# A change to a kernel

A Trainium2 kernel in raw Bass. Each change is traced through the code before it is run; then its result is given, and at the end why.

## The inputs

From the reference program:

~~~python
kernel_name = 'mk_flamingo_gated_d1_seqx_r4_7e94e8'
~~~

The reference program's inputs, by name, type and shape:

~~~text
x: float32 [4, 512, 512]
ctx_1024: float32 [4, 512, 256]
g_xattn: float32 [1]
g_ffn: float32 [1]
L0_xattn_Wq: float32 [128, 256]
L0_xattn_bq: float32 [128]
L0_xattn_Wk: float32 [128, 256]
L0_xattn_bk: float32 [128]
L0_ffn_gate_w: float32 [1408, 512]
L0_ffn_up_w: float32 [1408, 512]
L0_ffn_down_w: float32 [512, 1408]
L0_ffn_gate_s: float32 [1408]
L0_ffn_up_s: float32 [1408]
L0_ffn_down_s: float32 [512]
~~~

## The kernel

This version passes the check below.

~~~python
import concourse.bass as bass
from concourse import mybir
from concourse.alu_op_type import AluOpType as ALU
from contextlib import ExitStack
P = 128
B, S, C, D, F = 4, 512, 256, 128, 1408
T = S // P
CT = C // P
NU = F // P
NP = 3 * T
EPS = 1e-5
HI, LO = 0, 1
Q, K = 0, 1
GATE, UP, DOWN = 0, 1, 2
W3 = 3
WARM_UP = 10
DMA = 16
EVENTS = [("unit", 1), ("unit", 2), ("unit", 3), ("unit", 4), ("unit", 5), ("turn", (0, 1)),
          ("unit", 6), ("turn", (2,)), ("unit", 7), ("turn", (3,)), ("unit", 8), ("unit", 9), ("unit", 10),
          ("unit", NU)]
LAST_EVENTS = [e for e in EVENTS if e[0] == "unit" and e[1] < NU]
NE = len(EVENTS)
NTURN = sum(e[0] == "turn" for e in EVENTS)
STATS_AFTER, NORM_AFTER = 2, 4
def flamingo_kernel(nc, x, xT, ctxT, wqk, bqk, gates, w3, scales, down_s, out):
    f32, f32r, i32 = mybir.dt.float32, mybir.dt.float32r, mybir.dt.int32
    ACT = mybir.ActivationFunctionType
    AX = mybir.AxisListType
    ds = bass.ds
    x_rows = x.rearrange("b (t p) n -> b p t n", p=P)
    out_rows = out.rearrange("b (t p) n -> b p t n", p=P)
    xT_rows = xT.rearrange("b (k p) l -> b p k l", p=P)
    ctxT_rows = ctxT.rearrange("b (c p) s -> b p c s", p=P)
    with ExitStack() as stack:
        def sb(name, shape, dt=f32):
            return stack.enter_context(nc.sbuf_tensor(name, shape, dt))
        def sem(name):
            return stack.enter_context(nc.semaphore(name))
        X = sb("X", [P, B * T, S])
        Whi = sb("Whi", [P, W3, T * F], f32r)
        wraw = sb("wraw", [P, W3, F])
        actT = sb("actT", [P, 2, 2, T, S], f32r)
        mixT = sb("mixT", [P, 2, T, S], f32r)
        work = sb("work", [P, T, S])
        xraw = sb("xraw", [P, T, S])
        craw = sb("craw", [P, CT, S])
        csp = sb("csp", [P, 2, CT, S], f32r)
        qks = sb("qks", [P, 2, 2, S], f32r)
        wqs = sb("wqs", [P, 2, 2, CT, D], f32r)
        dsb = sb("dsb", [P, S])
        ident = sb("ident", [P, P])
        ones = sb("ones", [P, 1])
        half = sb("half", [P, T])
        zero = sb("zero", [P, 1])
        start = sb("start", [P, 2])
        epst = sb("epst", [P, T])
        bias = sb("bias", [P, 2])
        g2 = sb("g2", [P, 2])
        tg = sb("tg", [P, 2])
        usc = sb("usc", [P, 2, NU])
        st = sb("st", [P, T, 6])
        mv = sb("mv", [P, T, 2])
        ve = sb("ve", [P, T])
        rs = sb("rs", [P, T])
        ms = sb("ms", [P, T])
        s1 = sb("s1", [P, B * T])
        nb = sb("nb", [P, B * T])
        nmax = sb("nmax", [P, T])
        rsum = sb("rsum", [P, T])
        rinv = sb("rinv", [P, T])
        odd = sb("odd", [P, NP])
        oddp = sb("oddp", [P, 1])
        flag = sb("flag", [1, 1], i32)
        wqraw = work[:, 0, :]
        hid = work[:, 2:4, :]
        scaled = [work[:, 0, :], work[:, 1, :], wraw[:, 0, F - S:F], wraw[:, 1, F - S:F]]
        Whi_flat = Whi[:, :, :].rearrange("p m f -> p (m f)")
        wlo_gu = csp[:, :, :, :].rearrange("p a c s -> p (a c s)")
        wlo_dn = qks[:, :, :, :].rearrange("p a c s -> p (a c s)")
        actf = actT[:, :, :, :, :].rearrange("p e a k s -> p (e a k s)")
        Xf = X[:, :, :].rearrange("p t n -> p (t n)")
        def fl(ap):
            return ap.bitcast(f32)
        sc = stack.enter_context(nc.psum_tensor("sc", [P, T, S], f32))
        slot = stack.enter_context(nc.psum_tensor("slot", [P, 2, 2, S], f32))
        ctx_in, wqk_in, small_in, xt_in, x_in, const_in = (sem(n) for n in (
            "ctx_in", "wqk_in", "small_in", "xt_in", "x_in", "const_in"))
        w_in = [sem(f"w_in{n}") for n in range(W3)]
        ident_set, ident_ready = sem("ident_set"), sem("ident_ready")
        wqk_hi, wqk_lo, ctx_hi, ctx_lo = sem("wqk_hi"), sem("wqk_lo"), sem("ctx_hi"), sem("ctx_lo")
        proj_done, qk_hi, qk_lo = sem("proj_done"), sem("qk_hi"), sem("qk_lo")
        score_done, max_ready, exp_done, inv_ready, attn_ready = (sem(n) for n in (
            "score_done", "max_ready", "exp_done", "inv_ready", "attn_ready"))
        turned, turned_hi, turned_lo = sem("turned"), sem("turned_hi"), sem("turned_lo")
        xt_hi, xt_lo = sem("xt_hi"), sem("xt_lo")
        stats_raw, stats_ready, pool_step, scale_ready, tanh_ready = (sem(n) for n in (
            "stats_raw", "stats_ready", "pool_step", "scale_ready", "tanh_ready"))
        xt_scaled, const_set = sem("xt_scaled"), sem("const_set")
        x1_added, mix_scaled, shifted, mix_done, mix_free = sem("x1_added"), sem("mix_scaled"), sem("shifted"), sem("mix_done"), sem("mix_free")
        w_hi, w_checked, odd_summed, odd_total, flag_ready, dsb_ready = (sem(n) for n in (
            "w_hi", "w_checked", "odd_summed", "odd_total", "flag_ready", "dsb_ready"))
        stats2_raw, stats2_ready, rstd2_ready, normed = (sem(n) for n in (
            "stats2_raw", "stats2_ready", "rstd2_ready", "normed"))
        slot_ready, slot_free, silu_done, hid_hi, hid_lo, down_done = (sem(n) for n in (
            "slot_ready", "slot_free", "silu_done", "hid_hi", "hid_lo", "down_done"))
        out_free, bank_done, y_ready, y_last, y_out = (sem(n) for n in ("out_free", "bank_done", "y_ready", "y_last", "y_out"))
        raw_in, wlo_gu_ready, wlo_dn_ready = sem("raw_in"), sem("wlo_gu_ready"), sem("wlo_dn_ready")
        block = stack.enter_context(nc.Block())
        def by_weights(eng, program):
            eng.wait_ge(flag_ready, 1)
            some = eng.value_load(flag[0:1, 0:1], min_val=0, max_val=1)
            with eng.If(some > 0):
                program(True)
            with eng.Else():
                program(False)
        def events(b, last):
            for j, (kind, what) in enumerate(LAST_EVENTS if last else EVENTS):
                yield kind, what, b * NE + 1 + j, (1 + j) % 2
        @block.sync
        def _(sp):
            def load_piece(j, n):
                sp.dma_start(wraw[:, n, :], w3[ds(W3 * j + n, 1)].rearrange("o p f -> (o p) f")).then_inc(w_in[n], DMA)
            sp.dma_start(wqraw.rearrange("p (m c d) -> p m c d", m=2, c=CT),
                         wqk.rearrange("m (c p) d -> p m c d", p=P)).then_inc(wqk_in, DMA)
            sp.dma_start(craw[:, :, :], ctxT_rows[0]).then_inc(ctx_in, DMA)
            sp.dma_start(bias[:, :], bqk).then_inc(small_in, DMA)
            sp.dma_start(g2[:, :], gates.partition_broadcast(P)).then_inc(small_in, DMA)
            def load_context(b):
                sp.wait_ge(ctx_lo, b)
                sp.dma_start(craw[:, :, :], ctxT_rows[ds(b, 1)].rearrange("o p c s -> (o p) c s")).then_inc(ctx_in, DMA)
            def load_x(b):
                sp.wait_ge(x_in, b * DMA)
                sp.dma_start(Xf[:, ds(b * (T * S), T * S)].rearrange("p (t n) -> p t n", n=S),
                             x_rows[ds(b, 1)].rearrange("o p t n -> (o p) t n")).then_inc(x_in, DMA)
            def loads(b, more):
                if more:
                    load_context(b + 2)
                sp.wait_ge(xt_lo, (b + 1) * T)
                sp.dma_start(xraw[:, :, :], xT_rows[ds(b + 1, 1)].rearrange("o p k l -> (o p) k l")).then_inc(xt_in, DMA)
                for n in range(W3):
                    sp.wait_ge(w_checked, b * W3 + n + 1)
                    load_piece(b + 1, n)
                    if n == 0 and more:
                        load_x(b + 2)
            sp.dma_start(xraw[:, :, :], xT_rows[0]).then_inc(xt_in, DMA)
            load_context(1)
            sp.dma_start(X[:, 0:T, :], x_rows[0]).then_inc(x_in, DMA)
            load_piece(0, 0)
            sp.dma_start(usc[:, :, :].rearrange("p a u -> p (a u)"), scales).then_inc(const_in, DMA)
            sp.dma_start(dsb[:, :], down_s.partition_broadcast(P)).then_inc(const_in, DMA)
            load_piece(0, 1)
            load_piece(0, 2)
            load_x(1)
            with sp.Fori(0, B - 2) as b:
                loads(b, True)
            loads(B - 2, False)
            def phase_b(general):
                def raw_weights(b, i):
                    u, c = b * NU + i, (i % NU) * P
                    if not isinstance(b, int) or u > 0:
                        sp.wait_ge(wlo_dn_ready, u)
                    for m in (GATE, UP):
                        sp.dma_start(wraw[:, m, 0:T * P].rearrange("p (k c) -> p k c", c=P),
                                     w3[m * T:(m + 1) * T, :, c:c + P].rearrange("k p c -> p k c")).then_inc(raw_in, DMA)
                    for q in range(T):
                        at = (i % NU) * S + q * P
                        sp.dma_start(wraw[:, DOWN, q * P:(q + 1) * P],
                                     w3[DOWN * T + at // F, :, at % F:at % F + P]).then_inc(raw_in, DMA)
                def batch(b, last):
                    if general:
                        for kind, i, _, _ in events(b, last):
                            if kind == "unit":
                                raw_weights(b, i)
                    if not last:
                        sp.wait_ge(y_ready, (b + 1) * T)
                        sp.dma_start(out_rows[ds(b, 1)].rearrange("o p t n -> (o p) t n"),
                                     Xf[:, ds(b * (T * S), T * S)].rearrange("p (t n) -> p t n", n=S)).then_inc(y_out, DMA)
                    else:
                        for t, done, count in ((0, y_ready, b * T + 1), (1, y_last, 1), (2, y_ready, b * T + 2), (3, y_last, 2)):
                            sp.wait_ge(done, count)
                            sp.dma_start(out_rows[b][:, t, :], X[:, b * T + t, :]).then_inc(y_out, DMA)
                if general:
                    raw_weights(0, 0)
                with sp.Fori(0, B - 1) as b:
                    batch(b, False)
                batch(B - 1, True)
                sp.wait_ge(y_out, (B - 1 + T) * DMA)
            by_weights(sp, phase_b)
        @block.tensor
        def _(pe):
            MM = nc.tensor.matmul
            def project(b):
                pe.wait_ge(ctx_hi, b + 1)
                for m in (Q, K):
                    steps = [(wp, cp, c) for wp, cp in ((HI, HI), (LO, HI), (HI, LO)) for c in range(CT)]
                    for n, (wp, cp, c) in enumerate(steps):
                        if m == Q and n == 2 * CT:
                            pe.wait_ge(ctx_lo, b + 1)
                        last = MM(slot[:, 0, m, :], wqs[:, wp, m, c, :], csp[:, cp, c, :],
                                  start=(n == 0), stop=(n == len(steps) - 1))
                    last.then_inc(proj_done, 1)
            def scores(b):
                pe.wait_ge(qk_hi, 2 * b + 2)
                for t in range(T):
                    MM(sc[:, t, :], qks[:, HI, Q, t * P:(t + 1) * P], qks[:, HI, K, :], start=True, stop=False)
                pe.wait_ge(qk_lo, 2 * b + 2)
                for t in range(T):
                    MM(sc[:, t, :], qks[:, LO, Q, t * P:(t + 1) * P], qks[:, HI, K, :], start=False, stop=False)
                    MM(sc[:, t, :], qks[:, HI, Q, t * P:(t + 1) * P], qks[:, LO, K, :],
                       start=False, stop=True).then_inc(score_done, 1)
            def turn(bank, src, k):
                for t in range(T):
                    last = nc.tensor.transpose(bank[:, t * P:(t + 1) * P], src[:, t, k * P:(k + 1) * P], ident[:, :])
                return last
            def turn_attention(b):
                pe.wait_ge(attn_ready, (b + 1) * T)
                for k in range(T):
                    last = turn(sc[:, k, :], work, k)
                    if k % 2:
                        last.then_inc(turned, 1)
            def mix(b, t):
                if not isinstance(b, int) or b < B - 1 or t < 2:
                    pe.wait_ge(mix_free, b * T + t + 1)
                else:
                    pe.wait_ge(mix_scaled, t - 1)
                pe.wait_ge(xt_lo, b * T + t + 1)
                steps = ([(k, xp, HI) for k in range(T) for xp in (HI, LO)] + [(k, HI, LO) for k in range(T)])
                for n, (k, xp, ap) in enumerate(steps):
                    if t == 0 and k % 2 == 0 and xp == HI:
                        pe.wait_ge((turned_hi, turned_lo)[ap], 2 * b + k // 2 + 1)
                    last = MM(slot[:, 1, t % 2, :], actT[:, 0, xp, k, t * P:(t + 1) * P], mixT[:, ap, k, :],
                              start=(n == 0), stop=(n == len(steps) - 1))
                last.then_inc(mix_done, 1)
            pe.wait_ge(ident_ready, 2)
            for n in range(WARM_UP):
                MM(sc[:, 0, 0:P], ident[:, :], ident[:, :], start=True, stop=True)
            pe.wait_ge(wqk_lo, 1)
            project(0)
            scores(0)
            project(1)
            def attend(b, projected):
                turn_attention(b)
                if not projected:
                    project(b + 1)
                mix(b, 0)
                scores(b + 1)
                for t in range(1, T):
                    mix(b, t)
            attend(0, True)
            with pe.Fori(1, B - 1) as b:
                attend(b, False)
            turn_attention(B - 1)
            mix(B - 1, 0)
            mix(B - 1, 1)
            mix(B - 1, 2)
            pe.wait_ge(normed, T)
            for k in range(T):
                last = turn(sc[:, k, :], xraw, k)
                if k % 2:
                    last.then_inc(turned, 1)
            mix(B - 1, 3)
            def gate_up_first(m, k, ap):
                MM(slot[:, 0, m, :], Whi[:, m, k * F:k * F + P], actT[:, 1, ap, k, :], start=(k == 0 and ap == HI), stop=False)
            for k in range(T):
                if k % 2 == 0:
                    pe.wait_ge(turned_hi, 2 * B + k // 2 + 1)
                gate_up_first(GATE, k, HI)
            pe.wait_ge(mix_scaled, 3)
            pe.wait_ge(odd_summed, 1)
            MM(slot[0:1, 1, 0, 0:1], oddp[:, 0:1], ones[:, 0:1], start=True, stop=True).then_inc(odd_total, 1)
            for k in range(T):
                gate_up_first(UP, k, HI)
            pe.wait_ge(out_free, 2)
            for k in (0, 1):
                for m in (GATE, UP):
                    gate_up_first(m, k, LO)
            def phase_b(general):
                parts = ((HI, HI), (HI, LO), (LO, HI))[:3 if general else 2]
                def gate_up(b, i, s, first=False):
                    c, buf = (i % NU) * P, (b + 1 + i // NU) % 2
                    if general:
                        pe.wait_ge(wlo_gu_ready, b * NU + i + 1)
                    steps = [(m, k, n) for m in (GATE, UP) for k in range(T) for n in range(len(parts))]
                    if first:
                        pe.wait_ge(out_free, T)
                        steps = [(m, k, n) for m, k, n in steps if n == 2 or (n == 1 and k >= 2)]
                    for m, k, n in steps:
                        wp, ap = parts[n]
                        w = Whi[:, m, k * F + c:k * F + c + P] if wp == HI else wlo_gu[:, (m * T + k) * P:(m * T + k + 1) * P]
                        last = MM(slot[:, s, m, :], w, actf[:, ds(buf * (2 * T * S) + (ap * T + k) * S, S)],
                                  start=(k == 0 and n == 0), stop=(k == T - 1 and n == len(parts) - 1))
                    last.then_inc(slot_ready, 1)
                def down_step(b, i, t, n):
                    wp, hp = parts[n]
                    w = Whi[:, DOWN, i * S:(i + 1) * S] if wp == HI else wlo_dn[:, 0:S]
                    step = MM(sc[:, t, :], mixT[:, hp, i % T, t * P:(t + 1) * P], w,
                              start=(i == 0 and n == 0), stop=(i == NU - 1 and n == len(parts) - 1))
                    if i == NU - 1 and n == len(parts) - 1:
                        step.then_inc(bank_done, 1)
                    return step
                def down(b, i):
                    pe.wait_ge(hid_lo, b * NU + i + 1)
                    if general:
                        pe.wait_ge(wlo_dn_ready, b * NU + i + 1)
                    for t in range(T):
                        if i == 0:
                            pe.wait_ge(out_free, b * T + t + 1)
                        for n in range(len(parts)):
                            last = down_step(b, i, t, n)
                    if i < NU - 1:
                        last.then_inc(down_done, 1)
                def downs_after(i, late):
                    if not late or i < NU - 3:
                        return [i - 1]
                    return {NU - 3: [], NU - 2: [], NU - 1: [NU - 4, NU - 3]}[i]
                def last_downs(b):
                    pe.wait_ge(hid_lo, (b + 1) * NU)
                    for t in range(T):
                        for i in (NU - 2, NU - 1):
                            for n in range(len(parts)):
                                down_step(b, i, t, n)
                def batch(b, last):
                    for kind, what, e, s in events(b, last):
                        pe.wait_ge(slot_free, e + 1)
                        if kind == "unit":
                            gate_up(b, what, s)
                            for i in downs_after(what, last and not general):
                                down(b, i)
                        else:
                            for n, k in enumerate(what):
                                if k == 0:
                                    pe.wait_ge(normed, (b + 2) * T)
                                turned_now = turn(slot[:, s, n, :], xraw, k)
                            turned_now.then_inc(slot_ready, 1)
                    if last and general:
                        down(b, NU - 1)
                    elif last:
                        last_downs(b)
                gate_up(0, 0, 0, first=True)
                pe.wait_ge(mix_scaled, T)
                with pe.Fori(0, B - 1) as b:
                    batch(b, False)
                batch(B - 1, True)
            by_weights(pe, phase_b)
        @block.scalar
        def _(act):
            A = nc.scalar.activation
            def context_hi(b):
                act.wait_ge(ctx_in, (b + 1) * DMA)
                if not isinstance(b, int) or b > 0:
                    act.wait_ge(proj_done, 2 * b)
                A(csp[:, HI, :, :], craw[:, :, :], ACT.Copy).then_inc(ctx_hi, 1)
            def project_hi(b):
                for m in (Q, K):
                    act.wait_ge(proj_done, 2 * b + m + 1)
                    A(qks[:, HI, m, :], slot[:, 0, m, :], ACT.Identity, bias=bias[:, m:m + 1]).then_inc(qk_hi, 1)
            def exp(b):
                for t in range(T):
                    act.wait_ge(max_ready, b * T + t + 1)
                    A(work[:, t, :], sc[:, t, :], ACT.Exp, bias=nmax[:, t:t + 1],
                      accum_out=rsum[:, t:t + 1]).then_inc(exp_done, 1)
            def softmax(b):
                exp(b)
                for t in range(T):
                    act.wait_ge(inv_ready, 2 * b + t // 2 + 1)
                    A(work[:, t, :], work[:, t, :], ACT.Copy, scale=rinv[:, t:t + 1]).then_inc(attn_ready, 1)
            def turned_hi_half(b, h, dst):
                act.wait_ge(turned, 2 * b + h + 1)
                A(dst[:, 2 * h:2 * h + 2, :], sc[:, 2 * h:2 * h + 2, :], ACT.Copy).then_inc(turned_hi, 1)
            def shift(b, tiles):
                act.wait_ge(scale_ready, b + 1)
                for t in tiles:
                    row = Xf[:, ds(b * (T * S) + t * S, S)]
                    A(row, row, ACT.Identity, bias=nb[:, ds(b * T + t, 1)]).then_inc(shifted, 1)
            def weights_hi(j, n):
                act.wait_ge(w_in[n], (j + 1) * DMA)
                A(Whi_flat[:, ds((j * W3 + n) * F, F)], wraw[:, n, :], ACT.Copy).then_inc(w_hi, 1)
            act.wait_ge(wqk_in, DMA)
            A(wqs[:, HI, :, :, :].rearrange("p m c d -> p (m c d)"), wqraw, ACT.Copy).then_inc(wqk_hi, 1)
            context_hi(0)
            act.wait_ge(small_in, 2 * DMA)
            A(tg[:, :], g2[:, :], ACT.Tanh).then_inc(tanh_ready, 1)
            project_hi(0)
            context_hi(1)
            exp(0)
            weights_hi(0, 0)
            def attend(b, more):
                for h in range(2):
                    turned_hi_half(b, h, mixT[:, HI])
                project_hi(b + 1)
                shift(b, (0, 1))
                weights_hi(b, 1)
                shift(b, (2, 3))
                if more:
                    context_hi(b + 2)
                softmax(b + 1)
                weights_hi(b, 2)
                if more:
                    weights_hi(b + 1, 0)
            with act.Fori(0, B - 2) as b:
                attend(b, True)
            attend(B - 2, False)
            def scaled_mix(t):
                act.wait_ge(mix_done, (B - 1) * T + t + 1)
                A(work[:, t, :], slot[:, 1, t % 2, :], ACT.Identity, bias=nb[:, (B - 1) * T + t:(B - 1) * T + t + 1],
                  scale=s1[:, (B - 1) * T + t:(B - 1) * T + t + 1]).then_inc(mix_scaled, 1)
            for h in range(2):
                turned_hi_half(B - 1, h, mixT[:, HI])
            weights_hi(B - 1, 0)
            weights_hi(B - 1, 1)
            act.wait_ge(scale_ready, B)
            scaled_mix(0)
            weights_hi(B - 1, 2)
            scaled_mix(1)
            scaled_mix(2)
            for h in range(2):
                turned_hi_half(B, h, actT[:, 1, HI])
            scaled_mix(3)
            def phase_b(general):
                def unit(b, i, e, s):
                    act.wait_ge(slot_ready, e + 1)
                    A(craw[:, s, :], slot[:, s, GATE, :], ACT.Silu, scale=usc[:, GATE, i % NU:i % NU + 1]).then_inc(silu_done, 1)
                    act.wait_ge(slot_free, e + 3)
                    A(mixT[:, HI, (i % NU) % T, :], hid[:, s, :], ACT.Copy).then_inc(hid_hi, 1)
                def batch(b, last):
                    for kind, what, e, s in events(b, last):
                        if kind == "unit":
                            unit(b, what, e, s)
                        else:
                            act.wait_ge(slot_ready, e + 1)
                            A(actf[:, ds((b % 2) * (2 * T * S) + (HI * T + what[0]) * S, len(what) * S)],
                              slot[:, s, 0:len(what), :].rearrange("p k s -> p (k s)"), ACT.Copy).then_inc(turned_hi, 1)
                unit(0, 0, 0, 0)
                with act.Fori(0, B - 1) as b:
                    batch(b, False)
                batch(B - 1, True)
            by_weights(act, phase_b)
        @block.vector
        def _(dve):
            V = nc.vector
            def project_lo(b):
                for m in (Q, K):
                    dve.wait_ge(qk_hi, 2 * b + m + 1)
                    V.scalar_tensor_tensor(out=qks[:, LO, m, :], in0=slot[:, 0, m, :], scalar=bias[:, m:m + 1],
                                           in1=fl(qks[:, HI, m, :]), op0=ALU.add, op1=ALU.subtract).then_inc(qk_lo, 1)
            def row_stats(b, tiles, raw):
                for t in tiles:
                    V.bn_stats(st[:, t, :], Xf[:, ds(b * (T * S) + t * S, S)]).then_inc(raw, 1)
            def mean_variance(ready):
                for t in range(T):
                    last = V.bn_aggr(mv[:, t, :], st[:, t, :])
                last.then_inc(ready, 1)
            def softmax_max(b, n):
                for t in range(0, T, n):
                    dve.wait_ge(score_done, b * T + t + n)
                    V.tensor_reduce(nmax[:, t:t + n], sc[:, t:t + n, :], AX.X, ALU.max, negate=True).then_inc(max_ready, n)
            def inverse_sums(b, h):
                dve.wait_ge(exp_done, b * T + 2 * h + 2)
                V.reciprocal(rinv[:, 2 * h:2 * h + 2], rsum[:, 2 * h:2 * h + 2]).then_inc(inv_ready, 1)
            def turned_lo_half(b, h, dst, done, n):
                dve.wait_ge(turned_hi, 2 * b + h + 1)
                V.tensor_tensor(dst[:, LO, 2 * h:2 * h + 2, :], sc[:, 2 * h:2 * h + 2, :],
                                fl(dst[:, HI, 2 * h:2 * h + 2, :]), ALU.subtract).then_inc(done, n)
            def x1(b, t):
                dve.wait_ge(mix_done, b * T + t + 1)
                dve.wait_ge(shifted, b * T + t + 1)
                row = Xf[:, ds(b * (T * S) + t * S, S)]
                V.scalar_tensor_tensor(out=row, in0=slot[:, 1, t % 2, :], scalar=s1[:, ds(b * T + t, 1)],
                                       in1=row, op0=ALU.mult, op1=ALU.add).then_inc(mix_free, 1)
            def weights_check(j, n):
                dve.wait_ge(w_hi, j * W3 + n + 1)
                V.scalar_tensor_tensor(out=wraw[:, n, :], in0=wraw[:, n, :], scalar=1.0,
                                       in1=fl(Whi_flat[:, ds((j * W3 + n) * F, F)]), op0=ALU.mult, op1=ALU.not_equal,
                                       accum_out=odd[:, ds(j * W3 + n, 1)]).then_inc(w_checked, 1)
            def norm(b):
                dve.wait_ge(rstd2_ready, b + 1)
                for t in range(T):
                    V.tensor_scalar(xraw[:, t, :], Xf[:, ds(b * (T * S) + t * S, S)], mv[:, t, 0:1], rs[:, t:t + 1],
                                    ALU.subtract, ALU.mult).then_inc(normed, 1)
            dve.wait_ge(wqk_hi, 1)
            V.tensor_tensor(wqs[:, LO, :, :, :].rearrange("p m c d -> p (m c d)"), wqraw,
                            fl(wqs[:, HI, :, :, :].rearrange("p m c d -> p (m c d)")), ALU.subtract).then_inc(wqk_lo, 1)
            dve.wait_ge(ctx_hi, 1)
            V.tensor_tensor(csp[:, LO, :, :], craw[:, :, :], fl(csp[:, HI, :, :]), ALU.subtract).then_inc(ctx_lo, 1)
            project_lo(0)
            softmax_max(0, 1)
            for h in range(2):
                inverse_sums(0, h)
                dve.wait_ge(inv_ready, h + 1)
                for t in (2 * h, 2 * h + 1):
                    V.tensor_scalar(work[:, t, :], work[:, t, :], rinv[:, t:t + 1], None, ALU.mult).then_inc(attn_ready, 1)
            dve.wait_ge(x_in, DMA)
            row_stats(0, range(T), stats_raw)
            dve.wait_ge(stats_raw, T)
            mean_variance(stats_ready)
            def attend(b):
                for h in range(2):
                    turned_lo_half(b, h, mixT, turned_lo, 1)
                project_lo(b + 1)
                weights_check(b, 0)
                dve.wait_ge(x_in, (b + 2) * DMA)
                dve.wait_ge(scale_ready, b + 1)
                row_stats(b + 1, (0,), stats_raw)
                x1(b, 0)
                row_stats(b + 1, (1,), stats_raw)
                softmax_max(b + 1, 2)
                row_stats(b + 1, (2, 3), stats_raw)
                inverse_sums(b + 1, 0)
                dve.wait_ge(stats_raw, (b + 2) * T)
                x1(b, 1)
                inverse_sums(b + 1, 1)
                mean_variance(stats_ready)
                weights_check(b, 1)
                x1(b, 2)
                weights_check(b, 2)
                x1(b, 3)
            with dve.Fori(0, B - 1) as b:
                attend(b)
            for h in range(2):
                turned_lo_half(B - 1, h, mixT, turned_lo, 1)
            dve.wait_ge(scale_ready, B)
            row_stats(0, range(T), stats2_raw)
            dve.wait_ge(stats2_raw, T)
            mean_variance(stats2_ready)
            weights_check(B - 1, 0)
            dve.wait_ge(xt_lo, B * T)
            norm(0)
            weights_check(B - 1, 1)
            turned_lo_half(B, 0, actT[:, 1], out_free, 2)
            weights_check(B - 1, 2)
            dve.wait_ge(w_checked, NP)
            V.reduce_sum(oddp[:, :], odd[:, :], AX.X).then_inc(odd_summed, 1)
            dve.wait_ge(odd_total, 1)
            V.tensor_scalar(flag[:, :], slot[0:1, 1, 0, 0:1], 0.0, None, ALU.is_gt).then_inc(flag_ready, 1)
            turned_lo_half(B, 1, actT[:, 1], out_free, 2)
            dve.wait_ge(const_in, 2 * DMA)
            V.tensor_scalar(dsb[:, :], dsb[:, :], tg[:, 1:2], None, ALU.mult).then_inc(dsb_ready, 1)
            def phase_b(general):
                def unit(b, i, e, s):
                    if not (isinstance(b, int) and b == 0 and i == 0):
                        dve.wait_ge(hid_lo, b * NU + i)
                    dve.wait_ge(silu_done, b * NU + i + 1)
                    V.scalar_tensor_tensor(out=hid[:, s, :], in0=slot[:, s, UP, :], scalar=usc[:, UP, i % NU:i % NU + 1],
                                           in1=craw[:, s, :], op0=ALU.mult, op1=ALU.mult).then_inc(slot_free, 1)
                    dve.wait_ge(hid_hi, b * NU + i + 1)
                    V.tensor_tensor(mixT[:, LO, (i % NU) % T, :], hid[:, s, :], fl(mixT[:, HI, (i % NU) % T, :]),
                                    ALU.subtract).then_inc(hid_lo, 1)
                def batch(b, last):
                    turns = 0
                    for kind, what, e, s in events(b, last):
                        if kind == "unit":
                            if what == STATS_AFTER + 1 and not last:
                                dve.wait_ge(stats2_raw, (b + 2) * T)
                            unit(b, what, e, s)
                            if what == STATS_AFTER and not last:
                                row_stats(b + 1, range(T), stats2_raw)
                            if what == STATS_AFTER + 1 and not last:
                                mean_variance(stats2_ready)
                            if what == NORM_AFTER and not last:
                                norm(b + 1)
                        else:
                            turns += 1
                            dve.wait_ge(turned_hi, 2 * (B + 1) + b * NTURN + turns)
                            at, n = (b % 2) * (2 * T * S), len(what) * S
                            V.tensor_tensor(actf[:, ds(at + (LO * T + what[0]) * S, n)],
                                            slot[:, s, 0:len(what), :].rearrange("p k s -> p (k s)"),
                                            fl(actf[:, ds(at + (HI * T + what[0]) * S, n)]), ALU.subtract).then_inc(slot_free, 1)
                    if not last:
                        for t in range(T):
                            dve.wait_ge(bank_done, b * T + t + 1)
                            V.tensor_tensor(scaled[t], sc[:, t, :], dsb[:, :], ALU.mult).then_inc(out_free, 1)
                    else:
                        dve.wait_ge(y_ready, b * T)
                        for t in range(T):
                            dve.wait_ge(bank_done, b * T + t + 1)
                            V.tensor_tensor(scaled[t], sc[:, t, :], dsb[:, :], ALU.mult).then_inc(out_free, 1)
                            if t % 2:
                                dve.wait_ge(out_free, (b + 1) * T + t + 1)
                                V.tensor_tensor(X[:, b * T + t, :], X[:, b * T + t, :], scaled[t], ALU.add).then_inc(y_last, 1)
                dve.wait_ge(x1_added, T)
                unit(0, 0, 0, 0)
                dve.wait_ge(dsb_ready, 1)
                with dve.Fori(0, B - 1) as b:
                    batch(b, False)
                batch(B - 1, True)
            by_weights(dve, phase_b)
        @block.gpsimd
        def _(pool):
            G = nc.gpsimd
            G.memset(half[:, :], -0.5)
            G.memset(zero[:, :], 0.0).then_inc(const_set, 1)
            G.memset(epst[:, :], EPS).then_inc(const_set, 1)
            G.memset(ones[:, :], 1.0).then_inc(ident_ready, 1)
            G.memset(start[:, 0:1], 0.0).then_inc(mix_free, 2)
            G.memset(start[:, 1:2], 0.0).then_inc(slot_free, 2)
            G.memset(ident[:, :], 1.0).then_inc(ident_set, 1)
            pool.wait_ge(ident_set, 1)
            G.affine_select(out=ident[:, :], in_=ident[:, :], compare_op=ALU.is_equal, fill=0.0, base=0,
                            pattern=[[-1, P]], channel_multiplier=1).then_inc(ident_ready, 1)
            def split_x(b, t):
                cols = slice(t * P, (t + 1) * P)
                G.tensor_tensor(actT[:, 0, HI, :, cols], xraw[:, :, cols],
                                zero[:, 0:1].unsqueeze(1).to_broadcast([P, T, P]), ALU.add).then_inc(xt_hi, 1)
                pool.wait_ge(xt_hi, b * T + t + 1)
                G.tensor_tensor(actT[:, 0, LO, :, cols], xraw[:, :, cols], fl(actT[:, 0, HI, :, cols]),
                                ALU.subtract).then_inc(xt_lo, 1)
            def context_lo(b):
                pool.wait_ge(ctx_hi, b + 1)
                G.tensor_tensor(csp[:, LO, :, :], craw[:, :, :], fl(csp[:, HI, :, :]), ALU.subtract).then_inc(ctx_lo, 1)
            def rstd(step):
                G.tensor_tensor(ve[:, :], mv[:, :, 1], epst[:, :], ALU.add).then_inc(pool_step, 1)
                pool.wait_ge(pool_step, step)
                return G.tensor_tensor(rs[:, :], ve[:, :], half[:, :], ALU.pow)
            def scale_x(b):
                pool.wait_ge(stats_ready, b + 1)
                rstd(2 * b + 1).then_inc(pool_step, 1)
                G.tensor_scalar(ms[:, :], mv[:, :, 0], -1.0, None, ALU.mult)
                pool.wait_ge(pool_step, 2 * b + 2)
                G.tensor_tensor(s1[:, ds(b * T, T)], rs[:, :], tg[:, 0:1].to_broadcast([P, T]), ALU.mult).then_inc(xt_scaled, 1)
                pool.wait_ge(xt_scaled, b + 1)
                G.tensor_tensor(nb[:, ds(b * T, T)], ms[:, :], s1[:, ds(b * T, T)], ALU.mult).then_inc(scale_ready, 1)
            pool.wait_ge(const_set, 2)
            pool.wait_ge(xt_in, DMA)
            split_x(0, 0)
            split_x(0, 1)
            context_lo(1)
            split_x(0, 2)
            split_x(0, 3)
            pool.wait_ge(tanh_ready, 1)
            scale_x(0)
            def attend(b, more2):
                pool.wait_ge(xt_in, (b + 2) * DMA)
                for t in range(T):
                    pool.wait_ge(mix_done, b * T + t + 1)
                    split_x(b + 1, t)
                    if t == 0:
                        if more2:
                            context_lo(b + 2)
                        scale_x(b + 1)
            with pool.Fori(0, B - 2) as b:
                attend(b, True)
            attend(B - 2, False)
            def rstd2(b):
                pool.wait_ge(stats2_ready, b + 1)
                rstd(2 * B + b + 1).then_inc(rstd2_ready, 1)
            rstd2(0)
            for t in range(T):
                pool.wait_ge(mix_scaled, t + 1)
                row = X[:, (B - 1) * T + t, :]
                G.tensor_tensor(row, row, work[:, t, :], ALU.add).then_inc(x1_added, 1)
            def phase_b(general):
                def low_weights(b, i):
                    u, c = b * NU + i, (i % NU) * P
                    pool.wait_ge(raw_in, (u + 1) * (2 + T) * DMA)
                    if not isinstance(b, int) or u > 0:
                        pool.wait_ge(silu_done, u)
                    for m in (GATE, UP):
                        last = G.tensor_tensor(wlo_gu[:, m * T * P:(m + 1) * T * P].rearrange("p (k c) -> p k c", c=P),
                                               wraw[:, m, 0:T * P].rearrange("p (k c) -> p k c", c=P),
                                               fl(Whi[:, m, :]).rearrange("p (k f) -> p k f", f=F)[:, :, c:c + P], ALU.subtract)
                    last.then_inc(wlo_gu_ready, 1)
                    if i == NU:
                        pool.wait_ge(bank_done, (b + 1) * T)
                    elif i > 0:
                        pool.wait_ge(down_done, b * (NU - 1) + i)
                    G.tensor_tensor(wlo_dn[:, 0:S], wraw[:, DOWN, 0:S], fl(Whi[:, DOWN, (i % NU) * S:(i % NU + 1) * S]),
                                    ALU.subtract).then_inc(wlo_dn_ready, 1)
                def batch(b, last):
                    for kind, what, e, s in events(b, last):
                        if kind == "unit":
                            if general:
                                low_weights(b, what)
                            if what == STATS_AFTER + 2 and not last:
                                rstd2(b + 1)
                    for t in (0, 2) if last else range(T):
                        pool.wait_ge(out_free, (b + 1) * T + t + 1)
                        row = Xf[:, ds(b * (T * S) + t * S, S)]
                        G.tensor_tensor(row, row, scaled[t], ALU.add).then_inc(y_ready, 1)
                if general:
                    low_weights(0, 0)
                with pool.Fori(0, B - 1) as b:
                    batch(b, False)
                batch(B - 1, True)
            by_weights(pool, phase_b)
def kernel(**inputs):
    import numpy as np
    import concourse.bacc as bacc
    from concourse.bass_utils import run_bass_kernel_spmd
    a = {k: np.asarray(v) for k, v in inputs.items()}
    def rows(w, tiles):
        return w.reshape(tiles, P, -1).transpose(1, 0, 2).reshape(P, -1)
    arrays = {
        "x": a["x"],
        "xT": a["x"].transpose(0, 2, 1),
        "ctxT": a["ctx_1024"].transpose(0, 2, 1),
        "wqk": np.stack([a["L0_xattn_Wq"].T, a["L0_xattn_Wk"].T]),
        "bqk": np.stack([a["L0_xattn_bq"], a["L0_xattn_bk"]], axis=1),
        "gates": np.concatenate([a["g_xattn"], a["g_ffn"]]),
        "w3": np.concatenate([rows(a[f"L0_ffn_{w}_w"].T, n).reshape(P, T, F).transpose(1, 0, 2)
                              for w, n in (("gate", T), ("up", T), ("down", NU))]),
        "scales": np.concatenate([a["L0_ffn_gate_s"].reshape(NU, P).T, a["L0_ffn_up_s"].reshape(NU, P).T], axis=1),
        "down_s": a["L0_ffn_down_s"],
    }
    arrays = {k: np.ascontiguousarray(v) for k, v in arrays.items()}
    nc = bacc.Bacc("TRN2", target_bir_lowering=False, num_devices=1)
    args = [nc.dram_tensor(k, v.shape, mybir.dt.from_np(v.dtype), kind="ExternalInput").ap() for k, v in arrays.items()]
    out = nc.dram_tensor("out", (B, S, S), mybir.dt.float32, kind="ExternalOutput").ap()
    flamingo_kernel(nc, *args, out)
    return run_bass_kernel_spmd(nc, [arrays], core_ids=[0]).results[0]["out"]
~~~

## The check

Each version is built for the chip and then run in the instruction-level simulator with its race detector on. The run must end, and the outputs must be finite and agree with the reference within bounds. A version can fail by a data race, a semaphore race, a deadlock, NaN or inf, wrong values, a read of memory that it has not written, or a refusal by the build. The simulator fills memory that was never written with NaN and refuses most reads of bytes that still belong to an earlier tile.

## Change 1, to the kernel above

~~~diff
--- before.py
+++ after.py
@@ -36,6 +36,8 @@
             return stack.enter_context(nc.sbuf_tensor(name, shape, dt))
         def sem(name):
             return stack.enter_context(nc.semaphore(name))
+        def fl(ap):
+            return ap.bitcast(f32)
         X = sb("X", [P, B * T, S])
         Whi = sb("Whi", [P, W3, T * F], f32r)
         wraw = sb("wraw", [P, W3, F])
@@ -48,6 +50,7 @@
         qks = sb("qks", [P, 2, 2, S], f32r)
         wqs = sb("wqs", [P, 2, 2, CT, D], f32r)
         dsb = sb("dsb", [P, S])
+        mx = sb("mx", [P, S])
         ident = sb("ident", [P, P])
         ones = sb("ones", [P, 1])
         half = sb("half", [P, T])
@@ -60,27 +63,25 @@
         usc = sb("usc", [P, 2, NU])
         st = sb("st", [P, T, 6])
         mv = sb("mv", [P, T, 2])
-        ve = sb("ve", [P, T])
+        vm = sb("vm", [P, 2, T])
+        ve, ms = vm[:, 0, :], vm[:, 1, :]
         rs = sb("rs", [P, T])
-        ms = sb("ms", [P, T])
         s1 = sb("s1", [P, B * T])
         nb = sb("nb", [P, B * T])
-        nmax = sb("nmax", [P, T])
-        rsum = sb("rsum", [P, T])
-        rinv = sb("rinv", [P, T])
-        odd = sb("odd", [P, NP])
-        oddp = sb("oddp", [P, 1])
+        softmax_small = sb("softmax_small", [P, 3, T])
+        nmax, rsum, rinv = (softmax_small[:, n, :] for n in range(3))
+        odds = sb("odds", [P, NP + 1])
+        odd, oddp = odds[:, 0:NP], odds[:, NP:NP + 1]
         flag = sb("flag", [1, 1], i32)
         wqraw = work[:, 0, :]
         hid = work[:, 2:4, :]
         scaled = [work[:, 0, :], work[:, 1, :], wraw[:, 0, F - S:F], wraw[:, 1, F - S:F]]
+        mixed = [dsb, mx]
         Whi_flat = Whi[:, :, :].rearrange("p m f -> p (m f)")
         wlo_gu = csp[:, :, :, :].rearrange("p a c s -> p (a c s)")
         wlo_dn = qks[:, :, :, :].rearrange("p a c s -> p (a c s)")
         actf = actT[:, :, :, :, :].rearrange("p e a k s -> p (e a k s)")
         Xf = X[:, :, :].rearrange("p t n -> p (t n)")
-        def fl(ap):
-            return ap.bitcast(f32)
         sc = stack.enter_context(nc.psum_tensor("sc", [P, T, S], f32))
         slot = stack.enter_context(nc.psum_tensor("slot", [P, 2, 2, S], f32))
         ctx_in, wqk_in, small_in, xt_in, x_in, const_in = (sem(n) for n in (
@@ -147,13 +148,14 @@
             sp.dma_start(X[:, 0:T, :], x_rows[0]).then_inc(x_in, DMA)
             load_piece(0, 0)
             sp.dma_start(usc[:, :, :].rearrange("p a u -> p (a u)"), scales).then_inc(const_in, DMA)
-            sp.dma_start(dsb[:, :], down_s.partition_broadcast(P)).then_inc(const_in, DMA)
             load_piece(0, 1)
             load_piece(0, 2)
             load_x(1)
             with sp.Fori(0, B - 2) as b:
                 loads(b, True)
             loads(B - 2, False)
+            sp.wait_ge(x1_added, 2 * (B - 1))
+            sp.dma_start(dsb[:, :], down_s.partition_broadcast(P)).then_inc(const_in, DMA)
             def phase_b(general):
                 def raw_weights(b, i):
                     u, c = b * NU + i, (i % NU) * P
@@ -219,10 +221,12 @@
                     if k % 2:
                         last.then_inc(turned, 1)
             def mix(b, t):
-                if not isinstance(b, int) or b < B - 1 or t < 2:
-                    pe.wait_ge(mix_free, b * T + t + 1)
+                if t < 2:
+                    pe.wait_ge(mix_scaled, 2 * b + t + 1)
+                elif not isinstance(b, int) or b < B - 1:
+                    pe.wait_ge(mix_free, 2 * b + t - 1)
                 else:
-                    pe.wait_ge(mix_scaled, t - 1)
+                    pe.wait_ge(mix_scaled, 2 * B + t - 1)
                 pe.wait_ge(xt_lo, b * T + t + 1)
                 steps = ([(k, xp, HI) for k in range(T) for xp in (HI, LO)] + [(k, HI, LO) for k in range(T)])
                 for n, (k, xp, ap) in enumerate(steps):
@@ -265,7 +269,7 @@
                 if k % 2 == 0:
                     pe.wait_ge(turned_hi, 2 * B + k // 2 + 1)
                 gate_up_first(GATE, k, HI)
-            pe.wait_ge(mix_scaled, 3)
+            pe.wait_ge(mix_scaled, 2 * B + 3)
             pe.wait_ge(odd_summed, 1)
             MM(slot[0:1, 1, 0, 0:1], oddp[:, 0:1], ones[:, 0:1], start=True, stop=True).then_inc(odd_total, 1)
             for k in range(T):
@@ -337,7 +341,7 @@
                     elif last:
                         last_downs(b)
                 gate_up(0, 0, 0, first=True)
-                pe.wait_ge(mix_scaled, T)
+                pe.wait_ge(mix_scaled, 2 * B + T)
                 with pe.Fori(0, B - 1) as b:
                     batch(b, False)
                 batch(B - 1, True)
@@ -361,17 +365,26 @@
                       accum_out=rsum[:, t:t + 1]).then_inc(exp_done, 1)
             def softmax(b):
                 exp(b)
-                for t in range(T):
+                for t in range(T - 1):
                     act.wait_ge(inv_ready, 2 * b + t // 2 + 1)
                     A(work[:, t, :], work[:, t, :], ACT.Copy, scale=rinv[:, t:t + 1]).then_inc(attn_ready, 1)
             def turned_hi_half(b, h, dst):
                 act.wait_ge(turned, 2 * b + h + 1)
                 A(dst[:, 2 * h:2 * h + 2, :], sc[:, 2 * h:2 * h + 2, :], ACT.Copy).then_inc(turned_hi, 1)
-            def shift(b, tiles):
+            def shift(b):
                 act.wait_ge(scale_ready, b + 1)
-                for t in tiles:
+                for t in (0, 1):
                     row = Xf[:, ds(b * (T * S) + t * S, S)]
                     A(row, row, ACT.Identity, bias=nb[:, ds(b * T + t, 1)]).then_inc(shifted, 1)
+            def scaled_mix(b, t):
+                act.wait_ge(mix_done, b * T + t + 1)
+                if isinstance(b, int) and b == B - 1:
+                    act.wait_ge(scale_ready, B)
+                elif t == 2:
+                    act.wait_ge(scale_ready, b + 2)
+                to = work[:, t, :] if isinstance(b, int) and b == B - 1 else mixed[t - 2][:, :]
+                A(to, slot[:, 1, t % 2, :], ACT.Identity, bias=nb[:, ds(b * T + t, 1)],
+                  scale=s1[:, ds(b * T + t, 1)]).then_inc(mix_scaled, 1)
             def weights_hi(j, n):
                 act.wait_ge(w_in[n], (j + 1) * DMA)
                 A(Whi_flat[:, ds((j * W3 + n) * F, F)], wraw[:, n, :], ACT.Copy).then_inc(w_hi, 1)
@@ -388,34 +401,30 @@
                 for h in range(2):
                     turned_hi_half(b, h, mixT[:, HI])
                 project_hi(b + 1)
-                shift(b, (0, 1))
+                shift(b)
                 weights_hi(b, 1)
-                shift(b, (2, 3))
                 if more:
                     context_hi(b + 2)
                 softmax(b + 1)
                 weights_hi(b, 2)
+                scaled_mix(b, 2)
                 if more:
                     weights_hi(b + 1, 0)
+                scaled_mix(b, 3)
             with act.Fori(0, B - 2) as b:
                 attend(b, True)
             attend(B - 2, False)
-            def scaled_mix(t):
-                act.wait_ge(mix_done, (B - 1) * T + t + 1)
-                A(work[:, t, :], slot[:, 1, t % 2, :], ACT.Identity, bias=nb[:, (B - 1) * T + t:(B - 1) * T + t + 1],
-                  scale=s1[:, (B - 1) * T + t:(B - 1) * T + t + 1]).then_inc(mix_scaled, 1)
             for h in range(2):
                 turned_hi_half(B - 1, h, mixT[:, HI])
             weights_hi(B - 1, 0)
             weights_hi(B - 1, 1)
-            act.wait_ge(scale_ready, B)
-            scaled_mix(0)
+            scaled_mix(B - 1, 0)
             weights_hi(B - 1, 2)
-            scaled_mix(1)
-            scaled_mix(2)
+            scaled_mix(B - 1, 1)
+            scaled_mix(B - 1, 2)
             for h in range(2):
                 turned_hi_half(B, h, actT[:, 1, HI])
-            scaled_mix(3)
+            scaled_mix(B - 1, 3)
             def phase_b(general):
                 def unit(b, i, e, s):
                     act.wait_ge(slot_ready, e + 1)
@@ -457,13 +466,16 @@
             def inverse_sums(b, h):
                 dve.wait_ge(exp_done, b * T + 2 * h + 2)
                 V.reciprocal(rinv[:, 2 * h:2 * h + 2], rsum[:, 2 * h:2 * h + 2]).then_inc(inv_ready, 1)
+            def over_sum(b, t):
+                dve.wait_ge(inv_ready, 2 * b + t // 2 + 1)
+                V.tensor_scalar(work[:, t, :], work[:, t, :], rinv[:, t:t + 1], None, ALU.mult).then_inc(attn_ready, 1)
             def turned_lo_half(b, h, dst, done, n):
                 dve.wait_ge(turned_hi, 2 * b + h + 1)
                 V.tensor_tensor(dst[:, LO, 2 * h:2 * h + 2, :], sc[:, 2 * h:2 * h + 2, :],
                                 fl(dst[:, HI, 2 * h:2 * h + 2, :]), ALU.subtract).then_inc(done, n)
             def x1(b, t):
                 dve.wait_ge(mix_done, b * T + t + 1)
-                dve.wait_ge(shifted, b * T + t + 1)
+                dve.wait_ge(shifted, b * 2 + t + 1)
                 row = Xf[:, ds(b * (T * S) + t * S, S)]
                 V.scalar_tensor_tensor(out=row, in0=slot[:, 1, t % 2, :], scalar=s1[:, ds(b * T + t, 1)],
                                        in1=row, op0=ALU.mult, op1=ALU.add).then_inc(mix_free, 1)
@@ -486,9 +498,8 @@
             softmax_max(0, 1)
             for h in range(2):
                 inverse_sums(0, h)
-                dve.wait_ge(inv_ready, h + 1)
                 for t in (2 * h, 2 * h + 1):
-                    V.tensor_scalar(work[:, t, :], work[:, t, :], rinv[:, t:t + 1], None, ALU.mult).then_inc(attn_ready, 1)
+                    over_sum(0, t)
             dve.wait_ge(x_in, DMA)
             row_stats(0, range(T), stats_raw)
             dve.wait_ge(stats_raw, T)
@@ -510,10 +521,9 @@
                 x1(b, 1)
                 inverse_sums(b + 1, 1)
                 mean_variance(stats_ready)
+                over_sum(b + 1, T - 1)
                 weights_check(b, 1)
-                x1(b, 2)
                 weights_check(b, 2)
-                x1(b, 3)
             with dve.Fori(0, B - 1) as b:
                 attend(b)
             for h in range(2):
@@ -577,7 +587,7 @@
                             if t % 2:
                                 dve.wait_ge(out_free, (b + 1) * T + t + 1)
                                 V.tensor_tensor(X[:, b * T + t, :], X[:, b * T + t, :], scaled[t], ALU.add).then_inc(y_last, 1)
-                dve.wait_ge(x1_added, T)
+                dve.wait_ge(x1_added, 2 * B + 2)
                 unit(0, 0, 0, 0)
                 dve.wait_ge(dsb_ready, 1)
                 with dve.Fori(0, B - 1) as b:
@@ -591,7 +601,7 @@
             G.memset(zero[:, :], 0.0).then_inc(const_set, 1)
             G.memset(epst[:, :], EPS).then_inc(const_set, 1)
             G.memset(ones[:, :], 1.0).then_inc(ident_ready, 1)
-            G.memset(start[:, 0:1], 0.0).then_inc(mix_free, 2)
+            G.memset(start[:, 0:1], 0.0).then_inc(mix_scaled, 2)
             G.memset(start[:, 1:2], 0.0).then_inc(slot_free, 2)
             G.memset(ident[:, :], 1.0).then_inc(ident_set, 1)
             pool.wait_ge(ident_set, 1)
@@ -622,12 +632,17 @@
             pool.wait_ge(const_set, 2)
             pool.wait_ge(xt_in, DMA)
             split_x(0, 0)
+            context_lo(1)
             split_x(0, 1)
-            context_lo(1)
             split_x(0, 2)
             split_x(0, 3)
             pool.wait_ge(tanh_ready, 1)
             scale_x(0)
+            def add_mixed(b, t):
+                last = isinstance(b, int) and b == B - 1
+                pool.wait_ge(mix_scaled, 2 + 2 * b + (t + 1 if last else t - 1))
+                row = Xf[:, ds(b * (T * S) + t * S, S)]
+                G.tensor_tensor(row, row, work[:, t, :] if last else mixed[t - 2][:, :], ALU.add).then_inc(x1_added, 1)
             def attend(b, more2):
                 pool.wait_ge(xt_in, (b + 2) * DMA)
                 for t in range(T):
@@ -637,6 +652,8 @@
                         if more2:
                             context_lo(b + 2)
                         scale_x(b + 1)
+                for t in (2, 3):
+                    add_mixed(b, t)
             with pool.Fori(0, B - 2) as b:
                 attend(b, True)
             attend(B - 2, False)
@@ -645,9 +662,7 @@
                 rstd(2 * B + b + 1).then_inc(rstd2_ready, 1)
             rstd2(0)
             for t in range(T):
-                pool.wait_ge(mix_scaled, t + 1)
-                row = X[:, (B - 1) * T + t, :]
-                G.tensor_tensor(row, row, work[:, t, :], ALU.add).then_inc(x1_added, 1)
+                add_mixed(B - 1, t)
             def phase_b(general):
                 def low_weights(b, i):
                     u, c = b * NU + i, (i % NU) * P
~~~

### Trace

1. Hunks in diff order.
 - `fl` moves above its users. New tensor `mx` [P,S].
 - `ve`/`ms` become views of `vm`; `nmax`/`rsum`/`rinv` of `softmax_small`; `odd`/`oddp` of `odds`. `mixed = [dsb, mx]`.
 - SP: the `down_s` load into `dsb` moves behind `x1_added` >= 6.
 - PE: the waits of `mix` change between `mix_scaled` and `mix_free`; two later waits gain 2B.
 - ACT: `softmax` scales tiles 0-2 only; `shift` covers rows 0 and 1; `scaled_mix(b, t)` also runs for t=2,3 of batches 0-2.
 - DVE: `over_sum` scales tile 3; `x1(b,2)` and `x1(b,3)` go; `shifted` counts 2 per batch; the wait on `x1_added` becomes 2B+2.
 - Pool: the start memset raises `mix_scaled` by 2; `context_lo(1)` moves up one place; `add_mixed` is added.

2. SBUF space, bytes per partition. X 32768, Whi 67584, wraw 16896, actT 32768, mixT 16384, work 8192, xraw 8192, craw 4096, csp 8192, qks 8192, wqs 4096, dsb 2048, mx 2048, ident 512: 211968. The Trainium skill's SBUF page gives about 208 KiB usable after the descriptor scratch, about 212,800, so about 850 remain. The small tensors raw: ones 4, half 16, zero 4, start 8, epst 16, bias 8, g2 8, tg 8, usc 88, st 96, mv 32, vm 32, rs 16, s1 64, nb 64, softmax_small 48, odds 52, flag 4 = 568. Rounded to 32 bytes each they take 832, giving 212800. That leaves almost nothing. The allocator's rounding and any constants of its own are not printed, so a small doubt remains; the merged small tensors lower the count.

3. `mix_scaled` counts, B=4. Memset 2; ACT adds 2 in each of batches 0-2, giving 4, 6, 8; the last batch adds 4, giving 12. `mix(0,0)` waits 1 and `mix(0,1)` waits 2, both met by the memset. `mix(1,0)` waits 3, which is `scaled_mix(0,2)`, the last reader of `slot[:,1,0]`; `mix(1,1)` waits 4. `mix(3,0)` and `mix(3,1)` wait 7 and 8. `mix(3,2)` waits 2B+1 = 9, `scaled_mix(3,0)`; `mix(3,3)` waits 10. The flag matmul waits 11, after `scaled_mix(3,2)` read bank `slot[:,1,0]`. Phase B waits 12. Each count matches.

4. `mix_free` now holds only `x1` increments, 2 per batch. `mix(0,2)` waits 1 and `mix(0,3)` waits 2; `mix(1,2)` waits 3; `mix(2,3)` waits 6. Each names the DVE reader of the bank to be rewritten.

5. Could Pool's and ACT's increments of `mix_scaled` meet one wait in either order? ACT's first is behind `mix_done` >= 3, and PE reaches that only after its waits for 1 and 2, which only the memset can meet. The order is fixed.

6. `mixed` buffers. Write: ACT `scaled_mix(b,2)` into `dsb`. Read: Pool `add_mixed(b,2)` at `mix_scaled` >= 2+2b+1, so 3, 5, 7; t=3 waits 4, 6, 8. Does ACT's write for b=1 overtake Pool's read for b=0? `elif t == 2: act.wait_ge(scale_ready, b + 2)` asks for 3, which comes from `scale_x(2)` in Pool's `attend(1)`, behind both `add_mixed(0, ...)`. Each Pool core starts the next instruction only after its own share of the last, and an increment needs all eight cores (the Trainium skill's GPSIMD page), so the completion of `scale_x(2)` covers the earlier adds. t=3 follows on ACT behind the same wait.

7. `dsb` reload. `x1_added` gets 2 per batch, so 6 means the reads of batch 2 have finished, and each of those followed ACT's write. The last batch goes to `work`. DVE reads `dsb` only after `const_in` >= 2*DMA, the full sum of both loads. The `usc` load keeps its place. `x1_added` ends at 6+4 = 10 = 2B+2.

8. X rows. Rows 2 and 3 are written by Pool after `stats_ready`, which follows DVE's `x_in` wait and statistics. `nb` and `s1` for batch b are covered by `scale_ready` >= b+2 (B in the last batch). DVE later reads rows 2 and 3 of batch 0 for `stats2_raw`, where its removed `x1` once wrote them. Which wait replaces it? `dve.wait_ge(scale_ready, B)` needs `scale_x(3)` in Pool's `attend(2)`, behind `add_mixed` of batches 0 and 1. Rows of batch 2 on are read in phase B, behind `x1_added` >= 10. Rows 0 and 1: `shifted` waits 2b+1 and 2b+2, matching two shifts per batch.

9. Attention tile 3. `inverse_sums(b+1,1)` waits for all four exps, and `over_sum` then waits `inv_ready` 2(b+1)+2, which its reciprocal raises. `attn_ready` gets 3 from ACT and 1 from DVE, and PE waits for the full multiple of 4. Neither engine can raise it for the following batch before PE has passed, because the next exps need new scores behind `turn_attention`. ACT's next write of `work[:,3]` is behind the same chain.

10. The removed DVE waits on `mix_done` bT+3 and bT+4: what leaned on them? `mixT` LO is rewritten after `turned_hi` of the next batch, whose transposes PE issues after `mix(b,3)`; matmuls complete in order (TensorE page). The bank reuse moved to step 3.

11. Deadlock: ACT at `scaled_mix(b,2)` needs `scale_x(b+1)`, which needs DVE `mean_variance`, which needs exps already issued by ACT and `x1(b,1)`. That needs `mix(b,1)`, whose `mix_scaled` count 2b+2 was reached in the previous ACT trip. `scale_x(b+1)` also sits behind `context_lo(b+2)`, fed by `context_hi(b+2)`, earlier in ACT's trip. For its `mix_free` count `mix(b,2)` needs only `x1(b,0)`. `weights_hi(b,2)` needs a load issued in the previous SP trip; `weights_hi(b+1,0)` needs `weights_check(b,0)`, early in DVE's trip. SP's wait for 6 needs `add_mixed(2,3)`, which needs nothing from SP that is still unissued. No cycle.

12. `context_lo(1)` earlier: Pool waits `ctx_hi` >= 2. `context_hi(1)` needs `project(0)` and the second context load, which needs DVE's `ctx_lo` 1. None needs `xt_lo` of tile 1. `proj_done` >= 2 before `context_hi(1)` also protects `csp` LO.

13. Operands: ACT reads PSUM and writes SBUF, Pool touches SBUF only, and the [P,1] scale and bias are SBUF pointers. The value x + s1·mix + nb equals the former shift followed by x1. Views such as `nmax[:, t:t+n]` keep their shapes.

14. Weighing: no fault was found. The riskiest access is ACT's rewrite of `dsb`/`mx` against Pool's reads, closed by `act.wait_ge(scale_ready, b + 2)`. The remaining doubt is the tight space in step 2. The forecast is a pass.

Verdict before the run: it passes the check (chance of passing: 86 in 100).

### Result

The version passed the check.

## Why change 1 passed

A near version deadlocked:

~~~text
DeadlockException: Deadlock detected!
simulate(): machine quiescent with 6 timeline(s) still parked — deadlock:
  Core 0: ACT waits for PL, PL waits for ACT.
  The program has branches, so an instruction said to be still to come may never run.
  Core 0: ACT is stuck at I-4633 (FusedRegOps, just before kernel.py:386): x1_added (Sem135) is 0 and must be >= 2. PL I-4123 (TensorTensor, kernel.py:645) would add 1, but comes 1 instruction after I-4689, where PL is stuck; 7 more instructions would add to it.
[cut]
~~~

From that version to this one:

~~~diff
--- before.py
+++ after.py
@@ -379,8 +379,8 @@
             def scaled_mix(b, t):
                 act.wait_ge(mix_done, b * T + t + 1)
-                if isinstance(b, int):
-                    act.wait_ge(scale_ready, b + 1)
+                if isinstance(b, int) and b == B - 1:
+                    act.wait_ge(scale_ready, B)
                 elif t == 2:
-                    act.wait_ge(x1_added, (b + 1) * 2)
+                    act.wait_ge(scale_ready, b + 2)
                 to = work[:, t, :] if isinstance(b, int) and b == B - 1 else mixed[t - 2][:, :]
                 A(to, slot[:, 1, t % 2, :], ACT.Identity, bias=nb[:, ds(b * T + t, 1)],
~~~

The riskiest place is the reuse of `mixed = [dsb, mx]`. ACT's `scaled_mix(b, t)` overwrites a buffer that Pool's `add_mixed(b - 1, t)` must have read. ACT therefore needs a wait on Pool's progress that does not depend on its own coming write.

`elif t == 2: act.wait_ge(scale_ready, b + 2)` does this. At b=0 it asks for 2, given by `scale_x(1)`, which Pool issues before `add_mixed(0, 2)`. At b=1 it asks for 3, given by `scale_x(2)` in Pool's next `attend`, behind both adds of batch 0. At b=2 it asks for 4, behind the adds of batch 1. Tile 3 follows on ACT. The last batch writes `work`.

The near version had `act.wait_ge(x1_added, (b + 1) * 2)`. At b=0 that is 2, the count of batch 0's own adds. Those adds wait for `mix_scaled` >= 3, while the memset gives only 2 and the third must come from the held `scaled_mix(0, 2)`. The message matches: `x1_added` is 0 and must be >= 2, and a Pool `TensorTensor` would add 1 but comes after the point where PL is stuck. That this point is the `mix_scaled` wait is likely; the message does not name it.

The deciding rule comes from the code and the message: a wait before a write must not count the reads of the data which that write is about to produce.

On a chip. No chip run of this version is shown, and a pass in the simulator leaves that open.

The trace in hindsight. The forecast was right. Step 6 decided it: thresholds 3 and 4 on `scale_ready` order ACT's reuse of `dsb` and `mx`. Step 11 checked the reverse direction, that `scale_x(b+1)` needs nothing from the `scaled_mix` calls it gates.

One detail of step 11 is false at b=0: "count 2b+2 was reached in the previous ACT trip". There is no previous trip; the start memset gives the 2. The same holds for the load of `weights_hi(b,2)`: at b=0 it is `load_piece(0, 2)`, issued before SP's loop. The finding stands.

The recount of step 2 holds: 211968 + 832 = 212800, which takes almost all of the space. The 32-byte rounding was a guess; the build's acceptance settles the doubt about space. The counts 12 for `mix_scaled` and 10 for `x1_added` also hold.

To carry over. When a change lets one engine refill a buffer that another drains, evaluate the refill's wait at the first trip: it must be covered by the previous batch's drain or earlier work, not by the drain of the data about to be written. Then check at the second trip that the wait does lie behind the previous drain.
